# A change to a kernel

A Trainium2 kernel in Tile for eight cores. Each change is traced through the code before it is run; then its result is given, and at the end why.

## The inputs

From the reference program:

~~~python
kernel_name = 'mk_macaron_d1_jaxref_r8_71a774'
~~~

The reference program's inputs, by name, type and shape, before any split over the cores:

~~~text
L0_attn_x: bfloat16 [2, 2048, 256]
L0_attn_conv_w: bfloat16 [3, 256, 192]
L0_attn_conv_b: bfloat16 [192]
L0_attn_wq: bfloat16 [64, 8, 64]
L0_attn_bq: bfloat16 [8, 64]
L0_attn_wk: bfloat16 [64, 8, 64]
L0_attn_bk: bfloat16 [8, 64]
L0_attn_wv: bfloat16 [64, 8, 64]
L0_attn_bv: bfloat16 [8, 64]
L0_attn_wo: bfloat16 [8, 64, 64]
L0_attn_bo: bfloat16 [64]
L0_attn_proj_w: bfloat16 [64, 256]
L0_attn_proj_b: bfloat16 [256]
L0_ffn_gate_up_proj: bfloat16 [8, 352, 256]
L0_ffn_down_proj: bfloat16 [8, 256, 176]
L0_ffn_router_w: bfloat16 [8, 256]
~~~

## The kernel

This version passes the check below.

~~~python
import numpy as np
import concourse.bass as bass
import concourse.tile as tile
from concourse import mybir
BF = mybir.dt.bfloat16
FH = mybir.dt.float16
F32 = mybir.dt.float32
ACTF = mybir.ActivationFunctionType
ALU = mybir.AluOpType
AX = mybir.AxisListType
GROUPS = [list(range(8))]
def input_shard_spec():
    return {"L0_attn_x": ("core_a", ("core_b", "hbm"), None)}
def kernel(tc, ins, outs):
    nc = tc.nc
    V, S, G, T, DS = nc.vector, nc.scalar, nc.gpsimd, nc.tensor, nc.sync
    ins = {k: v[tuple(slice(None) for _ in v.shape)] for k, v in ins.items()}
    x = ins["L0_attn_x"]
    out = outs[0][:, :, :]
    with tc.sbuf_pool(name="const", bufs=1) as cp, \
            tc.sbuf_pool(name="work", bufs=2) as wp, \
            tc.psum_pool(name="ps", bufs=1) as pp:
        def ps(shape, dt, *_):
            n = int(np.prod(shape[1:]))
            t = pp.tile([128, 512 if dt == F32 else 1024], dt, tag="r", bufs=8, name="ps")
            v = t[0:shape[0], 0:n]
            if len(shape) == 3:
                v = v.rearrange("p (a b) -> p a b", a=shape[1])
            elif len(shape) == 4:
                v = v.rearrange("p (a b c) -> p a b c", a=shape[1], b=shape[2])
            return v
        wz = cp.tile([128, 512], BF, name="wz")
        V.memset(wz[:], 0.0)
        def ident(dt, name):
            t = cp.tile([128, 128], dt, name=name)
            G.memset(t[:], 0.0)
            G.affine_select(out=t[:], in_=t[:], compare_op=ALU.not_equal, fill=1.0, base=0,
                            pattern=[[-1, 128]], channel_multiplier=1)
            return t
        idb = ident(BF, "idb")
        idh = ident(FH, "idh")
        tb = cp.tile([128, 1], F32, name="tb")
        V.memset(tb[:], 0.0)
        S.activation(out=tb[:], in_=tb[:], func=ACTF.Silu)
        mh = cp.tile([128, 2], F32, name="mh")
        V.memset(mh[:], -0.5)
        xv = x.rearrange("a (t p) d -> p (a t) d", p=128)
        xs = [None] * 4
        xh = []
        for half in (1, 0):
            t = cp.tile([128, 2, 256], BF, name="xs%d" % half)
            (DS if half else S).dma_start(out=t[:], in_=xv[:, half * 2:half * 2 + 2, :])
            xs[half * 2], xs[half * 2 + 1] = t[:, 0, :], t[:, 1, :]
        gsrc = ins["L0_ffn_gate_up_proj"].rearrange("e r d -> (e r d)").rearrange("(s p f) -> p s f", s=2, p=128)
        wn = []
        JC = [(0, 3), (3, 6), (6, 9), (9, 11)]
        def load_wn(c):
            a, b = JC[c]
            t = cp.tile([128, 2, (b - a) * 256], BF, name="wn%d" % c)
            (DS, S)[c % 2].dma_start(out=t[:], in_=gsrc[:, :, a * 256:b * 256])
            wn.append(t)
        load_wn(0)
        rwn = cp.tile([8, 256], BF, name="rwn")
        S.dma_start(out=rwn[:], in_=ins["L0_ffn_router_w"])
        load_wn(1)
        wqkv = cp.tile([64, 3, 512], BF, name="wqkv")
        won = cp.tile([128, 4, 64], BF, name="won")
        pw = cp.tile([64, 256], BF, name="pw")
        for i, n in enumerate(("wq", "wk", "wv")):
            DS.dma_start(out=wqkv[:, i, :], in_=ins["L0_attn_" + n].rearrange("d h k -> d (h k)"))
        load_wn(2)
        load_wn(3)
        S.dma_start(out=won[:], in_=ins["L0_attn_wo"].rearrange("h k o -> (h k) o").rearrange("(c p) o -> p c o", p=128))
        S.dma_start(out=pw[:], in_=ins["L0_attn_proj_w"])
        dn = []
        for dt in range(2):
            t = cp.tile([128, 8, 176], BF, name="dn%d" % dt)
            DS.dma_start(out=t[:], in_=ins["L0_ffn_down_proj"][:, dt * 128:(dt + 1) * 128, :].rearrange("e p h -> p e h"))
            dn.append(t[:].rearrange("p e h -> p (e h)"))
        cw = cp.tile([128, 3, 2, 192], BF, name="cw")
        for t in range(3):
            DS.dma_start(out=cw[:, t, :, :],
                         in_=ins["L0_attn_conv_w"][t, :, :].rearrange("(k p) c -> p k c", p=128))
        bqv = cp.tile([128, 2, 4], BF, name="bqv")
        cb = cp.tile([128, 2], BF, name="cb")
        bo = cp.tile([64, 1], BF, name="bo")
        pbn = cp.tile([1, 256], BF, name="pbn")
        with nc.allow_non_contiguous_dma(reason="small bias columns"):
            DS.dma_start(out=bqv[:, 0, :], in_=ins["L0_attn_bq"].rearrange("h k -> (h k)").rearrange("(c p) -> p c", p=128))
            DS.dma_start(out=bqv[:, 1, :], in_=ins["L0_attn_bv"].rearrange("h k -> (h k)").rearrange("(c p) -> p c", p=128))
            cbs = ins["L0_attn_conv_b"]
            DS.dma_start(out=cb[0:64, 0:1], in_=cbs[64:128].unsqueeze(1))
            DS.dma_start(out=cb[64:128, 0:1], in_=cbs[64:128].unsqueeze(1))
            DS.dma_start(out=cb[0:64, 1:2], in_=cbs[0:64].unsqueeze(1))
            DS.dma_start(out=cb[64:128, 1:2], in_=cbs[128:192].unsqueeze(1))
            DS.dma_start(out=bo[:], in_=ins["L0_attn_bo"].unsqueeze(1))
            DS.dma_start(out=pbn[:], in_=ins["L0_attn_proj_b"].unsqueeze(0))
        pid = DS.partition_id()
        selt = np.zeros((8, 8), np.float32)
        for r in range(8):
            if r % 4:
                selt[r, r - 1] = 1.0
        seld = nc.inline_tensor(selt, name="halo_sel")
        hsel = cp.tile([128, 8], F32, name="hsel")
        DS.dma_start(out=hsel[:], in_=seld[bass.ds(pid, 1), :].partition_broadcast(128))
        pwm = ps([128, 512], F32, "t", 2)
        for i in range(6):
            T.matmul(pwm[:], lhsT=wz[:, 0:128], rhs=wz[:], start=True, stop=True)
        def ln_stats(src, tag):
            n = len(src)
            st = wp.tile([128, n, 6], F32, tag="st" + tag, name="st", bufs=3)
            mv = wp.tile([128, n, 2], F32, tag="mv" + tag, name="mv", bufs=3)
            for t in range(n):
                V.bn_stats(out=st[:, t, :], in_=src[t])
                V.bn_aggr(out=mv[:, t, :], in_=st[:, t, :])
            ve = wp.tile([128, n], F32, tag="ve" + tag, name="ve", bufs=3)
            V.tensor_scalar(out=ve[:], in0=mv[:, :, 1], scalar1=1e-5, scalar2=None, op0=ALU.add)
            rs = wp.tile([128, n], F32, tag="rs" + tag, name="rs", bufs=3)
            G.tensor_tensor(out=rs[:], in0=ve[:], in1=mh[:, 0:n], op=ALU.pow)
            return mv, rs
        def norm(src, mv, rs, t, tag):
            h = wp.tile([128, 256], FH, tag="h" + tag, name="h", bufs=3)
            V.tensor_scalar(out=h[:], in0=src, scalar1=mv[:, t, 0:1], scalar2=rs[:, t:t + 1],
                            op0=ALU.subtract, op1=ALU.mult)
            return h
        def transpose_h(h):
            pt = ps([128, 2, 128], FH, "t", 2)
            for k in range(2):
                T.transpose(pt[:, k, :], h[:, k * 128:(k + 1) * 128], idh[:])
            return pt
        h1T = [cp.tile([128, 2, 128], FH, name="h1T%d" % i) for i in range(4)]
        xT = cp.tile([128, 2, 512], BF, name="xT")
        lnx = [None, None]
        def ln_x(half):
            lnx[half] = ln_stats([xs[half * 2], xs[half * 2 + 1]], "a%d" % half)
            for c in (1, 0):
                pt = transpose_h(norm(xs[half * 2 + c], lnx[half][0], lnx[half][1], c, "a"))
                S.copy(out=h1T[half * 2 + c][:], in_=pt[:])
        selT = cp.tile([8, 8, 16], FH, name="selT")
        G.memset(selT[:], 0.0)
        G.affine_select(out=selT[:], in_=selT[:], compare_op=ALU.not_equal, fill=1.0, base=0,
                        pattern=[[-1, 8], [0, 16]], channel_multiplier=1)
        onesb = cp.tile([128, 128], BF, name="onesb")
        V.memset(onesb[:], 1.0)
        wT = [cp.tile([128, 2, 2, 128], BF, name="wT%d" % j) for j in range(11)]
        dT = [cp.tile([128, min(4, 11 - j), 256], BF, name="dT%d" % j) for j in (0, 4, 8)]
        def wt_transpose(j):
            pt = ps([128, 2, 2, 128], BF, "t", 2)
            w = wn[j // 3]
            o = (j % 3) * 256
            for k in range(2):
                for s in range(2):
                    T.transpose(pt[:, k, s, :], w[:, s, o + k * 128:o + (k + 1) * 128], idb[:])
            src = pt[:].rearrange("p k s (e g q) -> p g (k s e) q", g=2, q=16)
            dst = wT[j][:].rearrange("p g k (e q) -> p g (k e) q", q=16)
            if j % 2:
                S.copy(out=dst, in_=src)
            else:
                V.tensor_copy(out=dst, in_=src)
        def dn_transpose(i):
            n = min(4, 11 - i * 4)
            pt = ps([128, n, 2, 128], BF, "t", 2)
            for jj in range(n):
                for dt in range(2):
                    T.transpose(pt[:, jj, dt, :], dn[dt][:, bass.DynSlice(i * 4 + jj, 128, 11)], idb[:])
            (S.copy if i % 2 else V.tensor_copy)(
                out=dT[i][:].rearrange("p j d -> p (j d)"), in_=pt[:].rearrange("p j t d -> p (j t d)"))
        def router(lg, n, tag):
            m8 = wp.tile([128, n, 8], F32, tag="m8" + tag, name="m8")
            for t in range(n):
                V.max(out=m8[:, t, :], in_=lg[:, t, :])
            df = wp.tile([128, n], F32, tag="df" + tag, name="df")
            V.tensor_tensor(out=df[:], in0=m8[:, :, 0], in1=m8[:, :, 1], op=ALU.subtract)
            th = wp.tile([128, n], F32, tag="th" + tag, name="th")
            S.activation(out=th[:], in_=df[:], func=ACTF.Tanh, scale=0.5)
            hi = wp.tile([128, n], F32, tag="hi" + tag, name="hi")
            V.tensor_scalar(out=hi[:], in0=th[:], scalar1=0.5, scalar2=None, op0=ALU.mult)
            lo = wp.tile([128, n], F32, tag="lo" + tag, name="lo")
            V.tensor_scalar(out=lo[:], in0=th[:], scalar1=-0.25, scalar2=0.25, op0=ALU.mult, op1=ALU.add)
            bc = lambda a: a.unsqueeze(2).broadcast_to([128, n, 8])
            g1 = wp.tile([128, n, 8], F32, tag="g1" + tag, name="g1")
            V.tensor_tensor(out=g1[:], in0=lg[:], in1=bc(m8[:, :, 0]), op=ALU.is_ge)
            g2 = wp.tile([128, n, 8], F32, tag="g2" + tag, name="g2")
            V.tensor_tensor(out=g2[:], in0=lg[:], in1=bc(m8[:, :, 1]), op=ALU.is_ge)
            V.tensor_tensor(out=g1[:], in0=g1[:], in1=bc(hi[:]), op=ALU.mult)
            V.tensor_tensor(out=g1[:], in0=g1[:], in1=bc(lo[:]), op=ALU.add)
            cwt = wp.tile([128, n, 8], FH, tag="cwt" + tag, name="cwt")
            V.tensor_tensor(out=cwt[:], in0=g1[:], in1=g2[:], op=ALU.mult)
            pt = ps([8, n, 128], FH, "t", 2)
            for t in range(n):
                T.transpose(pt[:, t, :], cwt[:, t, :], idh[:])
            cT = wp.tile([8, n * 128], FH, tag="cT" + tag, name="cT")
            V.tensor_copy(out=cT[:], in_=pt[:].rearrange("e t p -> e (t p)"))
            px = ps([128, n * 128], F32, "t", 2)
            T.matmul(px[:], lhsT=selT[:].rearrange("e a b -> e (a b)"), rhs=cT[:], start=True, stop=True)
            cwx = wp.tile([128, n * 128], FH, tag="cwx" + tag, name="cwx")
            S.copy(out=cwx[:], in_=px[:])
            return cwx
        JG = [(0, 4), (4, 8), (8, 11)]
        def gate_up(hT, cwx, act, silus):
            for gi, (j0, j1) in enumerate(JG):
                n = j1 - j0
                pg = ps([128, n, 128], F32)
                pu = ps([128, n, 128], F32)
                for pt, g in ((pg, 0), (pu, 1)):
                    for j in range(j0, j1):
                        for k in range(2):
                            T.matmul(pt[:, j - j0, :], lhsT=wT[j][:, g, k, :], rhs=hT[:, k, :],
                                     start=(k == 0), stop=(k == 1))
                sg = wp.tile([128, 4, 128], FH, tag="sg", name="sg", bufs=4)
                silus.append(S.activation(out=sg[:, 0:n, :], in_=pg[:], func=ACTF.Silu))
                su = wp.tile([128, 4, 128], FH, tag="su", name="su", bufs=9)
                V.tensor_tensor(out=su[:, 0:n, :], in0=sg[:, 0:n, :], in1=pu[:], op=ALU.mult)
                a = wp.tile([128, 4, 128], FH, tag="act%d" % gi, name="act", bufs=3)
                (G if gi == 1 else V).tensor_tensor(out=a[:, 0:n, :], in0=su[:, 0:n, :],
                                                    in1=cwx.unsqueeze(1).broadcast_to([128, n, 128]), op=ALU.mult)
                act.append(a)
                yield
        def down(act):
            pd = ps([128, 256], F32)
            for j in range(11):
                T.matmul(pd[:], lhsT=act[j // 4][:, j % 4, :], rhs=dT[j // 4][:, j % 4, :],
                         start=(j == 0), stop=(j == 10))
            return pd
        rwT = cp.tile([128, 2, 8], BF, name="rwT")
        def first_router():
            pt = ps([128, 2, 8], BF, "t", 2)
            for k in range(2):
                T.transpose(pt[:, k, :], rwn[:, k * 128:(k + 1) * 128], idb[0:8, 0:8])
            V.tensor_copy(out=rwT[:], in_=pt[:])
            for k in range(2):
                pt = ps([128, 512], BF, "t", 2)
                for t in range(4):
                    T.transpose(pt[:, t * 128:(t + 1) * 128], xs[t][:, k * 128:(k + 1) * 128], idb[:])
                S.copy(out=xT[:, k, :], in_=pt[:])
            yield
            pl = ps([128, 5, 8], F32, "t", 2)
            for k in range(2):
                T.matmul(pl[:, 4, :], lhsT=onesb[:], rhs=rwT[:, k, :], start=(k == 0), stop=(k == 1))
            for t in range(4):
                for k in range(2):
                    T.matmul(pl[:, t, :], lhsT=xT[:, k, t * 128:(t + 1) * 128], rhs=rwT[:, k, :],
                             start=(k == 0), stop=(k == 1))
            csw = cp.tile([128, 8], F32, name="csw")
            V.tensor_copy(out=csw[:], in_=pl[:, 4, :])
            lg = wp.tile([128, 4, 8], F32, name="lg")
            for hh in range(2):
                sl = slice(hh * 2, hh * 2 + 2)
                mv, rs = lnx[hh]
                V.tensor_tensor(out=lg[:, sl, :], in0=mv[:, :, 0:1].broadcast_to([128, 2, 8]),
                                in1=csw[:].unsqueeze(1).broadcast_to([128, 2, 8]), op=ALU.mult)
                V.tensor_tensor(out=lg[:, sl, :], in0=pl[:, sl, :], in1=lg[:, sl, :], op=ALU.subtract)
                V.tensor_tensor(out=lg[:, sl, :], in0=lg[:, sl, :], in1=rs[:].unsqueeze(2).broadcast_to([128, 2, 8]), op=ALU.mult)
            yield
            cwx1.append(router(lg, 4, "a"))
        wqT = cp.tile([128, 4, 128], BF, name="wqT")
        wkT = cp.tile([128, 4, 2, 64], BF, name="wkT")
        wvT = cp.tile([128, 4, 2, 64], BF, name="wvT")
        am = cp.tile([128, 4, 128], FH, name="am")
        ub = cp.tile([128, 4], F32, name="ub")
        wop = cp.tile([128, 4, 256], FH, name="wop")
        bm = cp.tile([128, 4, 256], FH, name="bm")
        cst = cp.tile([128, 256], F32, name="cst")
        cbf = cp.tile([128, 2], F32, name="cbf")
        cwa = cp.tile([128, 3, 2, 2, 2, 64], BF, name="cwa")
        kbd = [cp.tile([128, 2, 128], FH, name="kbd%d" % b) for b in range(4)]
        vb = [cp.tile([128, 65], FH, name="vb%d" % b) for b in range(4)]
        mq = cp.tile([128, 128], BF, name="mq")
        ms = cp.tile([128, 128], BF, name="ms")
        def attn_consts():
            for t in (wqT, wkT, wvT):
                G.memset(t[:], 0.0)
            for b in range(4):
                G.memset(kbd[b][:], 0.0)
                G.memset(vb[b][:, 64:65], 1.0)
            G.memset(mq[:], 0.0)
            G.affine_select(out=mq[:], in_=mq[:], compare_op=ALU.is_ge, fill=-1e9, base=0,
                            pattern=[[-1, 128]], channel_multiplier=1)
            G.memset(ms[:], 0.0)
            G.affine_select(out=ms[:], in_=ms[:], compare_op=ALU.is_ge, fill=-1e9, base=0,
                            pattern=[[1, 128]], channel_multiplier=-1)
        def attn_fold():
            for i, dst in ((0, wqT), (1, wkT), (2, wvT)):
                pt = ps([128, 4, 64], BF, "t", 2)
                for c in range(4):
                    T.transpose(pt[:, c, :], wqkv[:, i, c * 128:(c + 1) * 128], idb[0:64, 0:64])
                if i == 0:
                    V.tensor_copy(out=dst[:, :, 0:64], in_=pt[:])
                else:
                    V.tensor_copy(out=dst[0:64, :, 0, :], in_=pt[0:64, :, :])
                    V.tensor_copy(out=dst[64:128, :, 1, :], in_=pt[64:128, :, :])
            pt = ps([64, 4, 128], BF, "t", 2)
            for c in range(4):
                T.transpose(pt[:, c, :], won[:, c, :], idb[:])
            woT = cp.tile([64, 4, 128], BF, name="woT")
            S.copy(out=woT[:], in_=pt[:])
            pa = ps([128, 4, 128], F32, "t", 2)
            for c in range(4):
                T.matmul(pa[:, c, :], lhsT=wqT[:, c, :], rhs=wkT[:, c, :, :].rearrange("p a b -> p (a b)"),
                         start=True, stop=True)
            S.activation(out=am[:], in_=pa[:], func=ACTF.Copy, scale=0.125)
            for hh in range(2):
                pt = ps([128, 2, 256], F32, "t", 2)
                for c in range(2):
                    T.matmul(pt[:, c, :], lhsT=woT[:, hh * 2 + c, :], rhs=pw[:], start=True, stop=True)
                S.copy(out=wop[:, hh * 2:hh * 2 + 2, :], in_=pt[:])
            for hh in range(2):
                pt = ps([128, 2, 256], F32, "t", 2)
                for c in range(2):
                    T.matmul(pt[:, c, :], lhsT=wvT[:, hh * 2 + c, :, :].rearrange("p a b -> p (a b)"),
                             rhs=wop[:, hh * 2 + c, :], start=True, stop=True)
                S.copy(out=bm[:, hh * 2:hh * 2 + 2, :], in_=pt[:])
        def attn_bias():
            pu_ = ps([128, 4], F32, "t", 2)
            for c in range(4):
                T.matmul(pu_[:, c:c + 1], lhsT=wkT[:, c, :, :].rearrange("p a b -> p (a b)"), rhs=bqv[:, 0, c:c + 1],
                         start=True, stop=True)
            V.tensor_scalar(out=ub[:], in0=pu_[:], scalar1=0.125, scalar2=None, op0=ALU.mult)
            pc = ps([128, 256], F32, "t", 2)
            for c in range(4):
                T.matmul(pc[:], lhsT=bqv[:, 1, c:c + 1].broadcast_to([128, 128]), rhs=wop[:, c, :],
                         start=(c == 0), stop=False)
            T.matmul(pc[:], lhsT=bo[:].broadcast_to([64, 128]), rhs=pw[:], start=False, stop=False)
            T.matmul(pc[:], lhsT=onesb[0:1, :], rhs=pbn[:], start=False, stop=True)
            S.copy(out=cst[:], in_=pc[:])
            G.tensor_copy(out=cbf[:], in_=cb[:])
            G.tensor_copy(out=cwa[:, :, :, 0, 0, :], in_=cw[:, :, :, 64:128])
            G.tensor_copy(out=cwa[:, :, :, 0, 1, :], in_=cw[:, :, :, 64:128])
            G.tensor_copy(out=cwa[:, :, :, 1, 0, :], in_=cw[:, :, :, 0:64])
            G.tensor_copy(out=cwa[:, :, :, 1, 1, :], in_=cw[:, :, :, 128:192])
        x1 = [cp.tile([128, 256], F32, name="x1_%d" % b) for b in range(4)]
        xr = [cp.tile([128, 256], F32, name="xr_%d" % b) for b in range(4)]
        x2 = [cp.tile([128, 256], F32, name="x2_%d" % b) for b in range(4)]
        h2T = [cp.tile([128, 2, 130], FH, name="h2T%d" % b) for b in range(4)]
        h3T = [cp.tile([128, 2, 128], FH, name="h3T%d" % b) for b in range(4)]
        ob = [cp.tile([128, 256], BF, name="ob%d" % b) for b in range(4)]
        hall = cp.tile([128, 8, 4], FH, name="hall")
        hm = cp.tile([128, 4], FH, name="hm")
        oall = [cp.tile([128, 8, 256], BF, name="oall%d" % b) for b in range(4)]
        sil1, sil2, cwx1 = [], [], []
        def ffn1(b, after_down=None):
            act = []
            yield from gate_up(h1T[b], cwx1[0][:, b * 128:(b + 1) * 128], act, sil1)
            pd = down(act)
            V.tensor_tensor(out=x1[b][:], in0=pd[:], in1=xs[b], op=ALU.add)
            G.tensor_tensor(out=xr[b][:], in0=x1[b][:], in1=cst[:], op=ALU.add)
            yield
            mv, rs = ln_stats([x1[b][:]], "b")
            h = norm(x1[b][:], mv, rs, 0, "b")
            yield
            pt = transpose_h(h)
            S.copy(out=h2T[b][:, :, 2:130], in_=pt[:])
            if b == 3:
                V.tensor_copy(out=hm[:].rearrange("p (k t) -> p k t", k=2), in_=pt[:, :, 126:128])
            else:
                V.tensor_copy(out=h2T[b + 1][:, :, 0:2], in_=pt[:, :, 126:128])
            yield
        exps = []
        def attention(b):
            pk = ps([128, 2, 128], F32, "t", 2)
            for m in (1, 0):
                i = 0
                for t in range(3):
                    for k in range(2):
                        T.matmul(pk[:, m, :], lhsT=cwa[:, t, k, m, :, :].rearrange("p a b -> p (a b)"),
                                 rhs=h2T[b][:, k, t:t + 128], start=(i == 0), stop=(i == 5))
                        i += 1
            qv = wp.tile([128, 128], FH, tag="qv", name="qv", bufs=4)
            V.tensor_scalar(out=qv[:], in0=pk[:, 1, :], scalar1=cbf[:, 1:2], scalar2=None, op0=ALU.add)
            for par in range(2):
                sl = slice(par * 64, par * 64 + 64)
                S.activation(out=kbd[b][sl, par, :], in_=pk[sl, 0, :], func=ACTF.Identity, bias=cbf[sl, 0:1])
            yield
            pq = ps([128, 4, 128], F32, "t", 2)
            for c in range(4):
                T.matmul(pq[:, c, :], lhsT=am[:, c, :], rhs=qv[:], start=True, stop=True)
            qt = wp.tile([128, 4, 128], FH, tag="qt", name="qt", bufs=4)
            V.tensor_tensor(out=qt[:], in0=pq[:], in1=ub[:].unsqueeze(2).broadcast_to([128, 4, 128]), op=ALU.add)
            yield
            mn = wp.tile([128, 4, 2], FH, tag="mn", name="mn", bufs=4)
            for hh in range(2):
                p1 = ps([128, 2, 2, 128], F32, "g", 2)
                T.matmul(p1[:].rearrange("p a b s -> p (a b) s"), lhsT=idb[:], rhs=mq[:].unsqueeze(1).broadcast_to([128, 4, 128]),
                         start=True, stop=False)
                for c in range(2):
                    T.matmul(p1[:, c, :, :].rearrange("p a s -> p (a s)"), lhsT=qt[:, hh * 2 + c, :],
                             rhs=kbd[b][:].rearrange("p a s -> p (a s)"), start=False, stop=(c == 1))
                V.tensor_reduce(out=mn[:, hh * 2:hh * 2 + 2, :], in_=p1[:], axis=AX.X, op=ALU.max, negate=True)
            pv = ps([128, 128], FH, "t", 2)
            T.transpose(pv[:], qv[:], idh[:])
            S.copy(out=vb[b][:, 0:64], in_=pv[:, 64:128])
            yield
            cx = wp.tile([128, 4, 2, 64], FH, tag="cx", name="cx", bufs=4)
            for par in range(2):
                p2 = ps([128, 4, 128], F32, "u", 2)
                T.matmul(p2[:], lhsT=idb[:], rhs=ms[:].unsqueeze(1).broadcast_to([128, 4, 128]), start=True, stop=False)
                T.matmul(p2[:], lhsT=kbd[b][:, par, :], rhs=qt[:].rearrange("p c q -> p (c q)"), start=False, stop=False)
                for c in range(4):
                    T.matmul(p2[:, c, :], lhsT=mn[:, c, par:par + 1].broadcast_to([128, 128]), rhs=idh[:],
                             start=False, stop=(c == 3))
                pr = wp.tile([128, 4, 128], BF, tag="P%d" % par, name="P", bufs=4)
                if par:
                    yield
                exps.append(S.activation(out=pr[:], in_=p2[:], func=ACTF.Exp))
                pcx = ps([128, 4, 65], F32, "d", 2)
                for c in range(4):
                    T.matmul(pcx[:, c, :], lhsT=pr[:, c, :], rhs=vb[b][:], start=True, stop=True)
                rd = wp.tile([128, 4], F32, tag="rd", name="rd", bufs=4)
                V.reciprocal(out=rd[:], in_=pcx[:, :, 64])
                V.tensor_tensor(out=cx[:, :, par, :], in0=pcx[:, :, 0:64], in1=rd[:].unsqueeze(2).broadcast_to([128, 4, 64]), op=ALU.mult)
            yield
            pt = ps([128, 4, 128], FH, "t", 2)
            for c in range(4):
                T.transpose(pt[:, c, :], cx[:, c, :, :].rearrange("p a d -> p (a d)"), idh[:])
            cxT = wp.tile([128, 4, 128], FH, tag="cxT", name="cxT", bufs=4)
            S.copy(out=cxT[:], in_=pt[:])
            yield
            po = ps([128, 256], F32, "d", 2)
            for c in range(4):
                T.matmul(po[:], lhsT=cxT[:, c, :], rhs=bm[:, c, :], start=(c == 0), stop=(c == 3))
            V.tensor_tensor(out=x2[b][:], in0=po[:], in1=xr[b][:], op=ALU.add)
            yield
            mv, rs = ln_stats([x2[b][:]], "c")
            h = norm(x2[b][:], mv, rs, 0, "c")
            yield
            pt = transpose_h(h)
            S.copy(out=h3T[b][:], in_=pt[:])
            yield
        def ffn2(b):
            pl2 = ps([128, 1, 8], F32)
            for k in range(2):
                T.matmul(pl2[:, 0, :], lhsT=h3T[b][:, k, :], rhs=rwT[:, k, :], start=(k == 0), stop=(k == 1))
            lg2 = wp.tile([128, 1, 8], F32, tag="lg2", name="lg2")
            V.tensor_copy(out=lg2[:], in_=pl2[:])
            cwx = router(lg2, 1, "b")
            act = []
            yield
            yield from gate_up(h3T[b], cwx[:], act, sil2)
            pd = down(act)
            V.tensor_tensor(out=ob[b][:], in0=pd[:], in1=x2[b][:], op=ALU.add)
            inc = cc.remote_dma_broadcast_einops(oall[b][:], ob[b][:], remote_sem=cc.sems[b], repeat="R p f -> S p R f")
            cc.wait_inc(cc.sems[b], inc, acquire=[oall[b][:]])
            DS.dma_start(out=of[:, b, :, :], in_=oall[b][:])
            yield
        def nosync(after, before, why):
            tc.add_manual_dep(after.ins, before.ins.name,
                              mybir.DependencyInfo(mybir.DependencyClass.NoSync, mybir.DependencyReason.DATA), reason=why)
        of = out.rearrange("a t d -> (a t) d").rearrange("(r b p) d -> p b r d", r=8, p=128)
        def run(*gens):
            gens = list(gens)
            while gens:
                for g in list(gens):
                    if next(g, gens) is gens:
                        gens.remove(g)
        def step(g, n=1):
            for _ in range(n):
                next(g, None)
        with tc.collective(replica_groups=GROUPS, shared_outs=[hall[:]] + [o[:] for o in oall], sems=5) as cc:
            ln_x(1)
            wt_transpose(0)
            r1 = first_router()
            step(r1)
            for j in range(1, 4):
                wt_transpose(j)
            ln_x(0)
            step(r1, 2)
            step(r1)
            f3, f2 = ffn1(3), ffn1(2)
            attn_consts()
            step(f3)
            for j in range(4, 8):
                wt_transpose(j)
            step(f3)
            for j in range(8, 11):
                wt_transpose(j)
            step(f3)
            step(f2, 3)
            for i in range(3):
                dn_transpose(i)
            attn_fold()
            attn_bias()
            run(f3)
            inc = cc.remote_dma_broadcast_einops(hall[:], hm[:], remote_sem=cc.sems[4], repeat="R p f -> S p R f")
            cc.wait_inc(cc.sems[4], inc, acquire=[hall[:]])
            run(f2, ffn1(1))
            f0, a3 = ffn1(0), attention(3)
            step(f0, 3)
            a2 = attention(2)
            run(f0, a3, a2)
            hw_ = cp.tile([128, 8, 4], F32, name="hw_")
            V.tensor_tensor(out=hw_[:], in0=hall[:], in1=hsel[:].unsqueeze(2).broadcast_to([128, 8, 4]), op=ALU.mult)
            with nc.allow_low_precision(reason="one nonzero term"):
                V.tensor_reduce(out=h2T[0][:, :, 0:2], in_=hw_[:].rearrange("p r (k t) -> p k t r", k=2), axis=AX.X, op=ALU.add)
            run(attention(1), attention(0))
            run(ffn2(3))
            run(ffn2(2))
            run(ffn2(1))
            run(ffn2(0))
            nosync(exps[0], sil1[-1], "exp table after silu")
            for e in exps:
                nosync(sil2[0], e, "silu table after exp")
~~~

## The check

Each version is built for the chip and then run in the instruction-level simulator with its race detector on. The run must end, and the outputs must be finite and agree with the reference within bounds. A version can fail by a data race, a semaphore race, a deadlock, NaN or inf, wrong values, a read of memory that it has not written, or a refusal by the build. The simulator fills memory that was never written with NaN and refuses most reads of bytes that still belong to an earlier tile. Tile gives a tile its slot at its first write; tiles of one tag take their slots in the order in which the code first writes them, while other ready work may be reordered; a deadlock over slots is found when the kernel is built.

## Change 1, to the kernel above

~~~diff
--- before.py
+++ after.py
@@ -108,18 +108,18 @@
             T.matmul(pwm[:], lhsT=wz[:, 0:128], rhs=wz[:], start=True, stop=True)
         def ln_stats(src, tag):
             n = len(src)
-            st = wp.tile([128, n, 6], F32, tag="st" + tag, name="st", bufs=3)
-            mv = wp.tile([128, n, 2], F32, tag="mv" + tag, name="mv", bufs=3)
+            st = wp.tile([128, n, 6], F32, tag="st" + tag, name="st", bufs=4)
+            mv = wp.tile([128, n, 2], F32, tag="mv" + tag, name="mv", bufs=4)
             for t in range(n):
                 V.bn_stats(out=st[:, t, :], in_=src[t])
                 V.bn_aggr(out=mv[:, t, :], in_=st[:, t, :])
-            ve = wp.tile([128, n], F32, tag="ve" + tag, name="ve", bufs=3)
-            V.tensor_scalar(out=ve[:], in0=mv[:, :, 1], scalar1=1e-5, scalar2=None, op0=ALU.add)
-            rs = wp.tile([128, n], F32, tag="rs" + tag, name="rs", bufs=3)
+            rs = wp.tile([128, n], F32, tag="rs" + tag, name="rs", bufs=4)
+            ve = wp.tile([128, n], F32, tag="ve" + tag, name="ve", bufs=4)
+            G.tensor_scalar(out=ve[:], in0=mv[:, :, 1], scalar1=1e-5, scalar2=None, op0=ALU.add)
             G.tensor_tensor(out=rs[:], in0=ve[:], in1=mh[:, 0:n], op=ALU.pow)
             return mv, rs
         def norm(src, mv, rs, t, tag):
-            h = wp.tile([128, 256], FH, tag="h" + tag, name="h", bufs=3)
+            h = wp.tile([128, 256], FH, tag="h" + tag, name="h", bufs=4)
             V.tensor_scalar(out=h[:], in0=src, scalar1=mv[:, t, 0:1], scalar2=rs[:, t:t + 1],
                             op0=ALU.subtract, op1=ALU.mult)
             return h
@@ -133,9 +133,13 @@
         lnx = [None, None]
         def ln_x(half):
             lnx[half] = ln_stats([xs[half * 2], xs[half * 2 + 1]], "a%d" % half)
+            yield
+            h = [norm(xs[half * 2 + c], lnx[half][0], lnx[half][1], c, "a") for c in (1, 0)]
+            yield
             for c in (1, 0):
-                pt = transpose_h(norm(xs[half * 2 + c], lnx[half][0], lnx[half][1], c, "a"))
+                pt = transpose_h(h[1 - c])
                 S.copy(out=h1T[half * 2 + c][:], in_=pt[:])
+                yield
         selT = cp.tile([8, 8, 16], FH, name="selT")
         G.memset(selT[:], 0.0)
         G.affine_select(out=selT[:], in_=selT[:], compare_op=ALU.not_equal, fill=1.0, base=0,
@@ -165,7 +169,7 @@
                     T.transpose(pt[:, jj, dt, :], dn[dt][:, bass.DynSlice(i * 4 + jj, 128, 11)], idb[:])
             (S.copy if i % 2 else V.tensor_copy)(
                 out=dT[i][:].rearrange("p j d -> p (j d)"), in_=pt[:].rearrange("p j t d -> p (j t d)"))
-        def router(lg, n, tag):
+        def router(lg, n, tag, res):
             m8 = wp.tile([128, n, 8], F32, tag="m8" + tag, name="m8")
             for t in range(n):
                 V.max(out=m8[:, t, :], in_=lg[:, t, :])
@@ -186,18 +190,20 @@
             V.tensor_tensor(out=g1[:], in0=g1[:], in1=bc(lo[:]), op=ALU.add)
             cwt = wp.tile([128, n, 8], FH, tag="cwt" + tag, name="cwt")
             V.tensor_tensor(out=cwt[:], in0=g1[:], in1=g2[:], op=ALU.mult)
+            yield
             pt = ps([8, n, 128], FH, "t", 2)
             for t in range(n):
                 T.transpose(pt[:, t, :], cwt[:, t, :], idh[:])
             cT = wp.tile([8, n * 128], FH, tag="cT" + tag, name="cT")
             V.tensor_copy(out=cT[:], in_=pt[:].rearrange("e t p -> e (t p)"))
+            yield
             px = ps([128, n * 128], F32, "t", 2)
             T.matmul(px[:], lhsT=selT[:].rearrange("e a b -> e (a b)"), rhs=cT[:], start=True, stop=True)
             cwx = wp.tile([128, n * 128], FH, tag="cwx" + tag, name="cwx")
             S.copy(out=cwx[:], in_=px[:])
-            return cwx
+            res.append(cwx)
         JG = [(0, 4), (4, 8), (8, 11)]
-        def gate_up(hT, cwx, act, silus):
+        def gate_up(hT, su, silus):
             for gi, (j0, j1) in enumerate(JG):
                 n = j1 - j0
                 pg = ps([128, n, 128], F32)
@@ -209,13 +215,19 @@
                                      start=(k == 0), stop=(k == 1))
                 sg = wp.tile([128, 4, 128], FH, tag="sg", name="sg", bufs=4)
                 silus.append(S.activation(out=sg[:, 0:n, :], in_=pg[:], func=ACTF.Silu))
-                su = wp.tile([128, 4, 128], FH, tag="su", name="su", bufs=9)
-                V.tensor_tensor(out=su[:, 0:n, :], in0=sg[:, 0:n, :], in1=pu[:], op=ALU.mult)
+                t = wp.tile([128, 4, 128], FH, tag="su%d" % gi, name="su", bufs=4)
+                V.tensor_tensor(out=t[:, 0:n, :], in0=sg[:, 0:n, :], in1=pu[:], op=ALU.mult)
+                su.append(t)
+                yield
+        def combine(su, cwx):
+            act = []
+            for gi, (j0, j1) in enumerate(JG):
+                n = j1 - j0
                 a = wp.tile([128, 4, 128], FH, tag="act%d" % gi, name="act", bufs=3)
-                (G if gi == 1 else V).tensor_tensor(out=a[:, 0:n, :], in0=su[:, 0:n, :],
+                (G if gi == 0 else V).tensor_tensor(out=a[:, 0:n, :], in0=su[gi][:, 0:n, :],
                                                     in1=cwx.unsqueeze(1).broadcast_to([128, n, 128]), op=ALU.mult)
                 act.append(a)
-                yield
+            return act
         def down(act):
             pd = ps([128, 256], F32)
             for j in range(11):
@@ -252,7 +264,8 @@
                 V.tensor_tensor(out=lg[:, sl, :], in0=pl[:, sl, :], in1=lg[:, sl, :], op=ALU.subtract)
                 V.tensor_tensor(out=lg[:, sl, :], in0=lg[:, sl, :], in1=rs[:].unsqueeze(2).broadcast_to([128, 2, 8]), op=ALU.mult)
             yield
-            cwx1.append(router(lg, 4, "a"))
+            yield from router(lg, 4, "a", cwx1)
+            yield
         wqT = cp.tile([128, 4, 128], BF, name="wqT")
         wkT = cp.tile([128, 4, 2, 64], BF, name="wkT")
         wvT = cp.tile([128, 4, 2, 64], BF, name="wvT")
@@ -289,33 +302,38 @@
                 else:
                     V.tensor_copy(out=dst[0:64, :, 0, :], in_=pt[0:64, :, :])
                     V.tensor_copy(out=dst[64:128, :, 1, :], in_=pt[64:128, :, :])
+                yield
             pt = ps([64, 4, 128], BF, "t", 2)
             for c in range(4):
                 T.transpose(pt[:, c, :], won[:, c, :], idb[:])
             woT = cp.tile([64, 4, 128], BF, name="woT")
             S.copy(out=woT[:], in_=pt[:])
+            yield
             pa = ps([128, 4, 128], F32, "t", 2)
             for c in range(4):
                 T.matmul(pa[:, c, :], lhsT=wqT[:, c, :], rhs=wkT[:, c, :, :].rearrange("p a b -> p (a b)"),
                          start=True, stop=True)
             S.activation(out=am[:], in_=pa[:], func=ACTF.Copy, scale=0.125)
+            yield
             for hh in range(2):
                 pt = ps([128, 2, 256], F32, "t", 2)
                 for c in range(2):
                     T.matmul(pt[:, c, :], lhsT=woT[:, hh * 2 + c, :], rhs=pw[:], start=True, stop=True)
                 S.copy(out=wop[:, hh * 2:hh * 2 + 2, :], in_=pt[:])
+            yield
             for hh in range(2):
                 pt = ps([128, 2, 256], F32, "t", 2)
                 for c in range(2):
                     T.matmul(pt[:, c, :], lhsT=wvT[:, hh * 2 + c, :, :].rearrange("p a b -> p (a b)"),
                              rhs=wop[:, hh * 2 + c, :], start=True, stop=True)
                 S.copy(out=bm[:, hh * 2:hh * 2 + 2, :], in_=pt[:])
-        def attn_bias():
+            yield
             pu_ = ps([128, 4], F32, "t", 2)
             for c in range(4):
                 T.matmul(pu_[:, c:c + 1], lhsT=wkT[:, c, :, :].rearrange("p a b -> p (a b)"), rhs=bqv[:, 0, c:c + 1],
                          start=True, stop=True)
             V.tensor_scalar(out=ub[:], in0=pu_[:], scalar1=0.125, scalar2=None, op0=ALU.mult)
+            yield
             pc = ps([128, 256], F32, "t", 2)
             for c in range(4):
                 T.matmul(pc[:], lhsT=bqv[:, 1, c:c + 1].broadcast_to([128, 128]), rhs=wop[:, c, :],
@@ -328,6 +346,7 @@
             G.tensor_copy(out=cwa[:, :, :, 0, 1, :], in_=cw[:, :, :, 64:128])
             G.tensor_copy(out=cwa[:, :, :, 1, 0, :], in_=cw[:, :, :, 0:64])
             G.tensor_copy(out=cwa[:, :, :, 1, 1, :], in_=cw[:, :, :, 128:192])
+            yield
         x1 = [cp.tile([128, 256], F32, name="x1_%d" % b) for b in range(4)]
         xr = [cp.tile([128, 256], F32, name="xr_%d" % b) for b in range(4)]
         x2 = [cp.tile([128, 256], F32, name="x2_%d" % b) for b in range(4)]
@@ -339,13 +358,15 @@
         oall = [cp.tile([128, 8, 256], BF, name="oall%d" % b) for b in range(4)]
         sil1, sil2, cwx1 = [], [], []
         def ffn1(b, after_down=None):
-            act = []
-            yield from gate_up(h1T[b], cwx1[0][:, b * 128:(b + 1) * 128], act, sil1)
+            su = []
+            yield from gate_up(h1T[b], su, sil1)
+            act = combine(su, cwx1[0][:, b * 128:(b + 1) * 128])
+            yield
             pd = down(act)
             V.tensor_tensor(out=x1[b][:], in0=pd[:], in1=xs[b], op=ALU.add)
             G.tensor_tensor(out=xr[b][:], in0=x1[b][:], in1=cst[:], op=ALU.add)
-            yield
             mv, rs = ln_stats([x1[b][:]], "b")
+            yield
             h = norm(x1[b][:], mv, rs, 0, "b")
             yield
             pt = transpose_h(h)
@@ -376,6 +397,9 @@
                 T.matmul(pq[:, c, :], lhsT=am[:, c, :], rhs=qv[:], start=True, stop=True)
             qt = wp.tile([128, 4, 128], FH, tag="qt", name="qt", bufs=4)
             V.tensor_tensor(out=qt[:], in0=pq[:], in1=ub[:].unsqueeze(2).broadcast_to([128, 4, 128]), op=ALU.add)
+            pv = ps([128, 128], FH, "t", 2)
+            T.transpose(pv[:], qv[:], idh[:])
+            S.copy(out=vb[b][:, 0:64], in_=pv[:, 64:128])
             yield
             mn = wp.tile([128, 4, 2], FH, tag="mn", name="mn", bufs=4)
             for hh in range(2):
@@ -386,25 +410,24 @@
                     T.matmul(p1[:, c, :, :].rearrange("p a s -> p (a s)"), lhsT=qt[:, hh * 2 + c, :],
                              rhs=kbd[b][:].rearrange("p a s -> p (a s)"), start=False, stop=(c == 1))
                 V.tensor_reduce(out=mn[:, hh * 2:hh * 2 + 2, :], in_=p1[:], axis=AX.X, op=ALU.max, negate=True)
-            pv = ps([128, 128], FH, "t", 2)
-            T.transpose(pv[:], qv[:], idh[:])
-            S.copy(out=vb[b][:, 0:64], in_=pv[:, 64:128])
             yield
             cx = wp.tile([128, 4, 2, 64], FH, tag="cx", name="cx", bufs=4)
+            prs = []
             for par in range(2):
-                p2 = ps([128, 4, 128], F32, "u", 2)
+                p2 = ps([128, 4, 128], F32)
                 T.matmul(p2[:], lhsT=idb[:], rhs=ms[:].unsqueeze(1).broadcast_to([128, 4, 128]), start=True, stop=False)
                 T.matmul(p2[:], lhsT=kbd[b][:, par, :], rhs=qt[:].rearrange("p c q -> p (c q)"), start=False, stop=False)
                 for c in range(4):
                     T.matmul(p2[:, c, :], lhsT=mn[:, c, par:par + 1].broadcast_to([128, 128]), rhs=idh[:],
                              start=False, stop=(c == 3))
                 pr = wp.tile([128, 4, 128], BF, tag="P%d" % par, name="P", bufs=4)
-                if par:
-                    yield
                 exps.append(S.activation(out=pr[:], in_=p2[:], func=ACTF.Exp))
-                pcx = ps([128, 4, 65], F32, "d", 2)
+                prs.append(pr)
+            yield
+            for par in range(2):
+                pcx = ps([128, 4, 65], F32)
                 for c in range(4):
-                    T.matmul(pcx[:, c, :], lhsT=pr[:, c, :], rhs=vb[b][:], start=True, stop=True)
+                    T.matmul(pcx[:, c, :], lhsT=prs[par][:, c, :], rhs=vb[b][:], start=True, stop=True)
                 rd = wp.tile([128, 4], F32, tag="rd", name="rd", bufs=4)
                 V.reciprocal(out=rd[:], in_=pcx[:, :, 64])
                 V.tensor_tensor(out=cx[:, :, par, :], in0=pcx[:, :, 0:64], in1=rd[:].unsqueeze(2).broadcast_to([128, 4, 64]), op=ALU.mult)
@@ -419,8 +442,8 @@
             for c in range(4):
                 T.matmul(po[:], lhsT=cxT[:, c, :], rhs=bm[:, c, :], start=(c == 0), stop=(c == 3))
             V.tensor_tensor(out=x2[b][:], in0=po[:], in1=xr[b][:], op=ALU.add)
-            yield
             mv, rs = ln_stats([x2[b][:]], "c")
+            yield
             h = norm(x2[b][:], mv, rs, 0, "c")
             yield
             pt = transpose_h(h)
@@ -432,10 +455,15 @@
                 T.matmul(pl2[:, 0, :], lhsT=h3T[b][:, k, :], rhs=rwT[:, k, :], start=(k == 0), stop=(k == 1))
             lg2 = wp.tile([128, 1, 8], F32, tag="lg2", name="lg2")
             V.tensor_copy(out=lg2[:], in_=pl2[:])
-            cwx = router(lg2, 1, "b")
-            act = []
-            yield
-            yield from gate_up(h3T[b], cwx[:], act, sil2)
+            su, cwx = [], []
+            rt, gu = router(lg2, 1, "b", cwx), gate_up(h3T[b], su, sil2)
+            for _ in range(3):
+                next(rt, None)
+                yield
+                next(gu, None)
+                yield
+            act = combine(su, cwx[0][:])
+            yield
             pd = down(act)
             V.tensor_tensor(out=ob[b][:], in0=pd[:], in1=x2[b][:], op=ALU.add)
             inc = cc.remote_dma_broadcast_einops(oall[b][:], ob[b][:], remote_sem=cc.sems[b], repeat="R p f -> S p R f")
@@ -446,56 +474,41 @@
             tc.add_manual_dep(after.ins, before.ins.name,
                               mybir.DependencyInfo(mybir.DependencyClass.NoSync, mybir.DependencyReason.DATA), reason=why)
         of = out.rearrange("a t d -> (a t) d").rearrange("(r b p) d -> p b r d", r=8, p=128)
-        def run(*gens):
-            gens = list(gens)
-            while gens:
-                for g in list(gens):
-                    if next(g, gens) is gens:
-                        gens.remove(g)
-        def step(g, n=1):
-            for _ in range(n):
-                next(g, None)
-        with tc.collective(replica_groups=GROUPS, shared_outs=[hall[:]] + [o[:] for o in oall], sems=5) as cc:
-            ln_x(1)
-            wt_transpose(0)
-            r1 = first_router()
-            step(r1)
-            for j in range(1, 4):
-                wt_transpose(j)
-            ln_x(0)
-            step(r1, 2)
-            step(r1)
-            f3, f2 = ffn1(3), ffn1(2)
-            attn_consts()
-            step(f3)
-            for j in range(4, 8):
-                wt_transpose(j)
-            step(f3)
-            for j in range(8, 11):
-                wt_transpose(j)
-            step(f3)
-            step(f2, 3)
-            for i in range(3):
-                dn_transpose(i)
-            attn_fold()
-            attn_bias()
-            run(f3)
+        def halo_send():
             inc = cc.remote_dma_broadcast_einops(hall[:], hm[:], remote_sem=cc.sems[4], repeat="R p f -> S p R f")
             cc.wait_inc(cc.sems[4], inc, acquire=[hall[:]])
-            run(f2, ffn1(1))
-            f0, a3 = ffn1(0), attention(3)
-            step(f0, 3)
-            a2 = attention(2)
-            run(f0, a3, a2)
+            yield
+        def halo_recv():
             hw_ = cp.tile([128, 8, 4], F32, name="hw_")
             V.tensor_tensor(out=hw_[:], in0=hall[:], in1=hsel[:].unsqueeze(2).broadcast_to([128, 8, 4]), op=ALU.mult)
             with nc.allow_low_precision(reason="one nonzero term"):
                 V.tensor_reduce(out=h2T[0][:, :, 0:2], in_=hw_[:].rearrange("p r (k t) -> p k t r", k=2), axis=AX.X, op=ALU.add)
-            run(attention(1), attention(0))
-            run(ffn2(3))
-            run(ffn2(2))
-            run(ffn2(1))
-            run(ffn2(0))
+            yield
+        def consts():
+            attn_consts()
+            yield
+        def seq(f, n):
+            for i in range(n):
+                f(i)
+                yield
+        plan = """
+            l1 l1 W W l1 r W W l0 C r l0 l1 f3 r W W f2 W W f3 r W W W f2 r l0 l0
+            f3 w w f2 w D w D w D w w f3 w f2 w f3
+            f1 f3 f2 f1 f3 hs f2 f1 f2 f0 f1 f0 f1 f0 a3 f1 f0 f1 a3 f0
+            a2 a3 a2 f0 a3 f0 a2 hr a1 a0 a2 a3 a1 a0 a2 a1 a3 a0 a2 a3 a1 a2 a3 a0 a2 a3 a1 g3 a2 a0
+            g3 a1 g3 a0 g3 a1 g3 a0 g2 g3 a1 a0 g2 a1 g2 g3 a0 g2 g2 g3 g1 g2 g0 g1 g2 g1 g1 g2
+            g1 g1 g0 g1 g0 g0 g1 g0 g0 g0 g0
+        """.split()
+        with tc.collective(replica_groups=GROUPS, shared_outs=[hall[:]] + [o[:] for o in oall], sems=5) as cc:
+            gens = {"l1": ln_x(1), "l0": ln_x(0), "W": seq(wt_transpose, 11), "D": seq(dn_transpose, 3),
+                    "r": first_router(), "w": attn_fold(), "C": consts(), "hs": halo_send(), "hr": halo_recv()}
+            for b in range(4):
+                gens["f%d" % b], gens["a%d" % b], gens["g%d" % b] = ffn1(b), attention(b), ffn2(b)
+            for k in plan:
+                next(gens[k], None)
+            for k, g in gens.items():
+                for _ in g:
+                    print("left over", k)
             nosync(exps[0], sil1[-1], "exp table after silu")
             for e in exps:
                 nosync(sil2[0], e, "silu table after exp")
~~~

### Trace

1. Hunks in order.
- `ln_stats`: tags st/mv/ve/rs go from 3 to 4 bufs; `ve` moves from V to `G.tensor_scalar`. `norm`: h gets 4 bufs.
- `ln_x` becomes a generator of 4 steps (stats, two norms, two transposes).
- `router` becomes a generator, appending `cwx` to `res` on its third advance.
- `gate_up` writes tags su0..su2 (bufs 4) and no longer needs `cwx`; the new `combine` makes act0..act2 (bufs 3), with G on gi 0.
- `first_router` delegates to the router: 5 steps.
- `attn_fold` absorbs `attn_bias`: 9 steps.
- `ffn1`: 7 steps, combine at 4, down and stats at 5.
- `attention`: 9 steps; pv moves to step 2, both p2/Exp to step 4, both pcx to step 5.
- `ffn2`: 8 steps; router and gate_up alternate, combine 7, send 8.
- The driver becomes `plan`, a flat list of generator names.

2. Is every read in the plan preceded by its write? Line one: l1(1), l1(2), W0, W1, l1(3) writes `h1T[3]`, r(1), W2, W3, l0(1), C, r(2). r(2) unpacks `mv, rs = lnx[hh]` for both halves; l1(1) and l0(1) have set them. Then l0(2), and l1(4) writes `h1T[2]`. f3(1) needs `h1T[3]` and wT[0..3], which W0..W3 wrote.
Then r(3), W4, W5, f2(1) with `h1T[2]`, W6, W7, f3(2) with wT[4..7], r(4), W8..W10, f2(2), r(5), l0(3), l0(4). There are eleven W in all. `cwx1` gets its entry at r(5).

3. `h = [norm(...) for c in (1, 0)]` puts c=1 at index 0, and `transpose_h(h[1 - c])` takes index 0 for c=1. The pairing is right. Tag "ha" sees four tiles in four slots.

4. Line two: f3(3) has wT[8..10]; w1, w2, f2(3), w3, D0, w4, D1, w5, D2, w6, w7, f3(4), w8, f2(4), w9, f3(5). The memsets of wqT/wkT/wvT came in C, before w1. w4 writes woT before w6 reads it; w6 writes wop before w7 and w9. f3(4) reads `cwx1[0]`, made at r(5). f3(5) calls `down`, reading dT[0..2] from D0..D2, and `xr` reads cst from w9. All nine w steps are spent, so ub, am, bm, cbf and cwa exist before any attention.

5. Line three: f1(1) reads `h1T[1]` from l0(3). f3(6), f2(5), f1(2), f3(7) writes `h2T[3][:, :, 2:130]` and hm; hs then sends hm. f2(6), f1(3), f2(7) writes columns 0:2 of h2T[3] and the body of h2T[2]. Next f0(1), f1(4), f0(2), f1(5), f0(3), and a3(1): its `h2T[b][:, k, t:t + 128]` reads columns 0..129, all written. f1(6), f0(4), f1(7) fills h2T[2]'s first two columns, a3(2), f0(5).

6. Line four opens with a2(1), after f1(7). Then a3(3), a2(2), f0(6), a3(4), f0(7), a2(3), hr, a1(1), a0(1). f0(7) gives the body of h2T[0] and the head of h2T[1]; hr gives the head of h2T[0] before a0(1). The acquire of hall in hs precedes hr's read.
The rest brings a3 to 9 just before a1(5) and g3(1), so h3T[3] is present. a2(9) follows. Line five's g2(1) comes after it; a1(9) and a0(9) precede g1(1) and g0(1). g3 ends at its eighth in line five, as does g2; line six completes g1 and then g0. Every generator is spent, and the leftover loop only passes the last yield.

7. In `attention`, does moving pv break anything? `pv` reads qv from step 1 and writes `vb[b][:, 0:64]`; column 64 was set to 1.0 in C. pcx at step 5 reads all 65. `prs[par]` holds P0 and P1, each tag having four tiles in four slots. cx is wholly written by both par trips at step 5 before step 6 transposes it. mn is complete at step 3 before p2's matmuls use it.

8. PSUM slots: every `ps` tile has tag "r", 8 bufs, one bank each. Could a tile live over a yield and close a cycle? In each step pg/pu, p1, the two p2, the two pcx, pt, px and pl are read inside the step that writes them. At most two overlap by code order (gate_up's pair, step 4's p2 one after another). The ninth tile's slot waits only on earlier code. No cycle forms. Each p2 starts with `start=True` over a full bank of its own, so the flags are not crossed by another group.

9. SBUF slots. su0: f3, f2, f1, f0, then g3(2) takes f3's slot, read at f3(4), far earlier; g2, g1, g0 likewise. act (3 slots): f3(4), f2(4), f1(4), then f0(4) needs f3(5), which precedes it. In the second half g3(7), g2(7), g1(7) and g0(7) follow the earlier downs the same way.
Router "b" tags have 2 slots. cwt lives from g(1) to g(3): g1(1) needs g3(3) finished, and it is; g0(1) comes before g1(3), giving two live tiles, while g2(3) is already done. cT lives from g(3) to g(5): g1(3) needs g3(5), and g0(3) needs g2(5); both are earlier. cwx lives from g(5) to g(7): g1(5) needs g3(7), g0(5) needs g2(7); both are earlier. sg and rd are consumed in their own step.

10. In `ffn2`, is `cwx[0]` there at combine? Three `next(rt, None)` run: to cwt, to cT, and the third appends, then ends with the default None. Three `next(gu, None)` give su three tiles. Yes.

11. Activation edges: `exps[0]` (a3(4)) after `sil1[-1]` (f0(3)), which is earlier in the plan. `sil2[0]` is g3(2); the last Exp is a0(4), before g3(1). Both edges agree with code order, so neither makes a cycle with slot waits.

12. GpSimd operands: `ve` from mv and the new gi 0 product from su[0] and cwx are all SBUF. The Trainium skill bars GpSimd from PSUM, and none of these is there. Each element stays on its partition, and Tile supplies the waits. `rs` is requested before `ve` but written after, under different tags.

13. Space: su grows from 9 to 12 KiB, h by 1.5 KiB and the statistics by under 1 KiB. A rough sum of const and work is near 160 KiB against about 208 usable, so growth does not decide.

14. Collective: the five sends keep the order hs, g3, g2, g1, g0, each on its own `cc.sems` entry and followed by its own wait, identically on all cores. The inner form of `wait_inc` is not printed; its pairing with the send is unaltered.

15. Weighing: no fault was found. The riskiest new access is a0's read of h2T[0] under the hand-made order, closed by `f0(7)` and `hr` standing before the first `a0`; next is the two-slot router tags under interleaving, closed by step 9. The forecast is that the version passes.

Verdict before the run: it passes the check (chance of passing: 92 in 100).

### Result

The version passed the check.

## Why change 1 passed

A near version read memory that it had not written, or went out of bounds:

~~~text
concourse.bass_interp.WorkerFailure: Worker process crashed during simulation: 1 (exit code 1), 2 (exit code 1), 3 (exit code 1), 4 (exit code 1), 5 (exit code 1), 6 (exit code 1), 7 (exit code 1), 8 (exit code 1)
Worker 1 raised RuntimeError: Attempt to read data for sbuf tensor cst_207 (id: 58) accessed memory that's uninitialized
(The other workers' errors are in this exception's `raised`, and on stderr.)
~~~

From that version to this one:

~~~diff
--- before.py
+++ after.py
@@ -493,10 +493,10 @@
                 yield
         plan = """
-            l1 l1 l1 l1 W W r W W C l0 l0 l1 r
-            f3 W W W W l0 l0 r f3 f2 W W W f3 r w w f2 r f2 D w D f3 w D f2 f3 w w
-            f1 f2 f3 f1 f3 hs f1 f2 f1 f2
-            f0 f1 a3 f0 f1 a3 f1 a2 f0 a3 a2 f0 f0 a2 f0 a3 f0 hr
-            a1 a0 a2 a3 a1 a0 a2 a1 a3 a0 a2 a3 a1 a3 a2 a0 a3 a1 a2 g3 g3 a0 a1 a2 g3 g3
-            a0 a1 g3 g3 g3 a0 a1 g2 a1 a0 g2 g3 a0 g2 g2 g2 g2 g1 g2 g1 g2 g1 g1 g0 g1 g0 g1 g0
+            l1 l1 W W l1 r W W l0 C r l0 l1 f3 r W W f2 W W f3 r W W W f2 r l0 l0
+            f3 w w f2 w D w D w D w w f3 w f2 w f3
+            f1 f3 f2 f1 f3 hs f2 f1 f2 f0 f1 f0 f1 f0 a3 f1 f0 f1 a3 f0
+            a2 a3 a2 f0 a3 f0 a2 hr a1 a0 a2 a3 a1 a0 a2 a1 a3 a0 a2 a3 a1 a2 a3 a0 a2 a3 a1 g3 a2 a0
+            g3 a1 g3 a0 g3 a1 g3 a0 g2 g3 a1 a0 g2 a1 g2 g3 a0 g2 g2 g3 g1 g2 g0 g1 g2 g1 g1 g2
+            g1 g1 g0 g1 g0 g0 g1 g0 g0 g0 g0
         """.split()
         with tc.collective(replica_groups=GROUPS, shared_outs=[hall[:]] + [o[:] for o in oall], sems=5) as cc:
~~~

The place most easily broken is the flat `plan`, because it now decides alone which generator step runs before which. `attn_fold` has nine steps, and only the ninth writes the tile, at `S.copy(out=cst[:], in_=pc[:])`. The fifth step of `ffn1` reads it at `G.tensor_tensor(out=xr[b][:], in0=x1[b][:], in1=cst[:], op=ALU.add)`.

Here the second plan line, `f3 w w f2 w D w D w D w w f3 w f2 w f3`, holds nine `w`. The last stands before the final `f3`, which is `f3`'s fifth step, so `cst` is written before it is read.

The near version differs only in `plan`. Its second line has six `w`, two of them after the fifth `f3`, and no other line has any. Steps seven to nine would come only in the leftover loop, after every reader. Its message names `cst` as uninitialized. It does not name the reader, but the `xr` line is the only one in the code that reads `cst`, and `f3` is the first to reach it in the plan.

The deciding rule has two parts: Tile makes a read wait only for a write that precedes it in the code, and the simulator refuses most reads of never-written bytes, as the message shows for `cst`.

On a chip. No chip run of this version is shown, and a pass in the simulator leaves that open.

The trace in hindsight. The forecast was right. Step 4 decided it: "`xr` reads cst from w9", with all nine `w` counted before f3(5). A recount of the whole plan confirms steps 2 to 11: five `r`, eleven `W`, seven steps per `f`, nine per `a`, eight per `g`.

Step 14's "followed by its own wait" is false: `cc.wait_inc` executes nothing by default and makes later accesses of the `acquire=` buffers wait. It also leaned on a form it called not printed. The accesses held here are the read of `hall` that makes `hw_` and the output DMAs that read `oall`.

Step 15 ranked `h2T[0]` riskiest; the near run broke at `cst`, which step 4 had closed. The pass settles the doubts about slots and space at the build, and those about order in the simulator only.

To carry over. When generator steps are rescheduled by a flat plan string, count the entries of each producer up to every consumer's reading step; a producer with too few entries runs its last writes only in the leftover loop, after the reads.
